# A change to a kernel

A Trainium2 kernel in raw Bass. Each change is traced through the code before it is run; then its result is given, and at the end why.

## The inputs

The reference program's inputs, by name, type and shape:

~~~text
L0_attn_hidden_states: float32 [8, 256, 256]
L0_attn_Wq: float32 [256, 256]
L0_attn_Wk: float32 [64, 256]
L0_attn_Wv: float32 [64, 256]
L0_attn_Wo: float32 [256, 256]
L0_ffn_gate_w: float32 [16, 256]
L0_ffn_expert_bias: float32 [16]
L0_ffn_w1: float32 [16, 256, 176]
L0_ffn_w2: float32 [16, 176, 256]
L0_ffn_w3: float32 [16, 256, 176]
L0_ffn_sw1: float32 [256, 352]
L0_ffn_sw2: float32 [352, 256]
L0_ffn_sw3: float32 [256, 352]
L0_c: float32 [8, 256]
L0_wmod: float32 [256, 1536]
~~~

## The kernel

This version passes the check below. Parts that the changes do not touch are left out, as marked.

~~~python
from contextlib import ExitStack
import math
import numpy as np
import concourse.bass as bass
from concourse import mybir
ALU = mybir.AluOpType
ACT = mybir.ActivationFunctionType
AX = mybir.AxisListType
F32 = mybir.dt.float32
F32R = mybir.dt.float32r
BF16 = mybir.dt.bfloat16
U32 = mybir.dt.uint32
I32 = mybir.dt.int32
P = 128
B, S, HID = 8, 256, 256
QT = S // P
NT = B * QT
KC = HID // P
H, KV, D = 8, 2, 32
REP = H // KV
QKV = (H + 2 * KV) * D
NG = H + 2 * KV
WINDOW = 64
SOFTCAP = 30.0
Q_SCALE = 256.0
THETA = 1000000.0
SCORE_TO_TANH = Q_SCALE / float(np.sqrt(np.float32(D))) / SOFTCAP
MASKED_P = float(np.exp(np.float32(-SOFTCAP)))
LN_EPS, QK_EPS = 1e-5, 1e-6
E, INTER, TOPK, G, TOPK_G = 16, 176, 4, 4, 2
EG = E // G
SHARED = 2
NE = E + SHARED
HA = 112
HB = INTER - HA
HW = INTER + HB
FAR = 1e30
W13, W2A, W2B = KC * 2 * INTER, HID, HID
O2A, O2B = W13, W13 + W2A
O13L, O2AL = W13 + W2A + W2B, 2 * W13 + W2A + W2B
RAW = W13 + W2A + W2B
WE = RAW + W13 + W2A
EARLY = 7
ROW = HID + 2 * E
CAP = P + NT * P
# ... lines 46 to 58 stand in the diff
K1, K0, SC = 128, 192, 320
PC = 384
def constants():
    inv = (1.0 / np.float32(THETA) ** (np.arange(0, D, 2, dtype=np.float32) / np.float32(D))).astype(np.float32)
    freqs = np.arange(S, dtype=np.float32)[:, None] * inv[None, :]
    cos, sin = np.cos(freqs).astype(np.float32), np.sin(freqs).astype(np.float32)
    rope = np.stack([np.concatenate([cos, cos], 1), np.concatenate([-sin, sin], 1)], 1)
    rope = rope.reshape(QT, P, 2, D).transpose(1, 2, 0, 3)
    lower = (np.arange(G)[None, :] < np.arange(G)[:, None]).astype(np.float32)
    key, col = np.arange(P)[:, None], np.arange(SC)[None, :]
    key, query = np.where(col < K1, key + P, key), np.where(col < K1, col + P, col - K1)
    allowed = (key <= query) & (key > query - WINDOW)
    p = np.arange(P)
    wide = lambda x: np.ascontiguousarray(np.broadcast_to(np.asarray(x, np.float32).reshape(1, -1), (P, np.size(x))))
    fill = P * np.arange(E)
    fill[0] = -1
    return {
        "mask": np.where(allowed, 0.0, -1e5).astype(np.float32),
        "rope": np.ascontiguousarray(rope),
        "ident": np.eye(P, dtype=np.float32),
        "before": (p[:, None] < p[None, :]).astype(np.float32),
        "small": np.concatenate([
            wide(lower),
            wide(np.arange(E)),
            wide(CAP * np.arange(E) + P),
            wide(fill),
            (TOPK * (np.arange(NT)[None, :] * P + p[:, None])).astype(np.float32),
            (TOPK * NT * P + np.arange(TILES)[None, :] * P + p[:, None]).astype(np.float32),
            p[:, None].astype(np.float32),
            (p[:, None] - P).astype(np.float32),
            (P * p[:, None]).astype(np.float32),
        ], 1),
    }
SMALL = {}
for _name, _n in (("lower", G * G), ("iota", E), ("base", E), ("fill", E), ("tok", NT), ("spare", TILES), ("row", 1), ("behind", 1), ("rows", 1)):
    SMALL[_name] = slice(sum(x.stop - x.start for x in SMALL.values()), sum(x.stop - x.start for x in SMALL.values()) + _n)
SMALL_N = sum(x.stop - x.start for x in SMALL.values())
GROUPS = [(0, 4), (4, 4), (8, 2), (10, 2), (12, 2), (14, 2)]
LAST = len(GROUPS) - 1
SPLIT_IN = {-1: (0, 1), 0: (2, 3), 1: (4, 5), 2: (6,)}
CHOSEN = {3: 0, 5: 1, 6: 2, 7: 3}
SENT = {4: (0, 1), 5: (2, 3), 6: (4, 5)}
TWO_HT, TWO_Y = 6, 3
ROUTE1 = ("sig biased gmax ggt geq geqm ggt rank gfar*2 maskg masked top*N idx*N idxf onehot picked pick cum*N "
          "wsel wsum*2 cw id2 id3 ids")
ROUTE2 = "place place_k slot_f slots"
TABLES = "edge upto count filled tiles origin upto_end end past origin mine own_row own_e cols*2 tables*3 pad masks"
WORKED = {}
_total = 1
for _m in range(len(GROUPS) + 1):
    for _step in (ROUTE1 + " " + ROUTE2 if _m <= LAST else TABLES).split():
# ... lines 110 to 113 left out
def build(nc, a, out):
    with ExitStack() as whole:
        def sb(name, shape, dt=F32, ctx=whole):
            return ctx.enter_context(nc.sbuf_tensor(name, shape, dt))
        def sem(name):
            return whole.enter_context(nc.semaphore(name))
        mod_rows = nc.dram_tensor("mod_rows", [B, 4, HID], F32, kind="Internal").ap()
        x1d = nc.dram_tensor("x1d", [NT, P, HID], F32, kind="Internal").ap()
        rows_d = nc.dram_tensor("rows_d", [SLOT_ROWS, ROW], F32, kind="Internal").ap()
        y_d = nc.dram_tensor("y_d", [Y_ROWS, HID], F32, kind="Internal").ap()
        hrow = sb("hrow", [P, NT, ROW])
        gate_t = hrow[:, :, HID:HID + E]
        ident = sb("ident", [P, P])
        slots = sb("slots", [P, NT, TOPK], U32)
        raw = sb("raw", [P, 2, RAW])
        shared = sb("w_shared", [P, SHARED, WE], F32R)
# ... lines 130 to 134 left out
        r = named({
            "small": sb("small", [P, SMALL_N]), "bias": sb("bias", [P, E]), "before": sb("before", [P, P], BF16),
            "ones": sb("ones", [P, P], BF16), "cum": sb("cum", [P, NT + 1, E], BF16), "slots": slots,
            "worked": sem("r_worked"), "small_in": sem("r_small_in"), "before_set": sem("r_before_set"), "ones_set": sem("r_ones_set"),
            "counted": sem("r_counted"), "placed": sem("r_placed"), "sent": [sem(f"r_sent{b}") for b in range(B)],
        })
        low = sb("w_low", [P, EARLY - SHARED, WE])
        stage = {n: nc.alloc_sbuf_tensor_at(f"w_stage{n}", [P, RAW], F32, offset=address(nc, low) + 4 * (n - SHARED) * WE)
                 for n in sorted(set(STAGED.values())) if n > 0}
        routed = nc.alloc_sbuf_tensor_at("w_routed", [P, E, WE], F32R, offset=address(nc, low))
        w = named({
            "raw": raw, "shared": shared, "routed": routed, "stage": stage,
            "raw_in": {place: sem(f"w_raw_in{j}") for j, place in enumerate(sorted(set(PLACE_OF.values())))},
            "high": sem("w_high"), "low_p": sem("w_low_p"), "low_d": sem("w_low_d"), "low_b": sem("w_low_b"),
        })
        attention(nc, a, out, mod_rows, x1d, rows_d, y_d, hrow, gate_t, ident, t, w, r)
def address(nc, tensor):
    return nc.lookup_mloc(tensor).addr
def home(w, n):
    return w.shared[:, n] if n < SHARED else w.routed[:, n - SHARED]
def unsplit(w, n):
    place = PLACE_OF[n]
    return w.raw[:, -1 - place] if place < 0 else w.stage[place][:]
def split_done(eng, w, n):
    eng.wait_ge(w.low_d if n in LOW_DVE else w.low_p, LOWS[n])
    eng.wait_ge(w.low_b, n + 1)
def load_raw(eng, a, w, n):
    if BEFORE[n] is not None:
        split_done(eng, w, BEFORE[n])
# ... lines 164 to 177 left out
def after(eng, sem, count):
    if not (isinstance(count, int) and count <= 0):
        eng.wait_ge(sem, count)
def attention(nc, a, out, mod_rows, x1d, rows_d, y_d, hrow, gate_t, ident, tab, w, r):
    with ExitStack() as ctx:
        def sb(name, shape, dt=F32):
            return ctx.enter_context(nc.sbuf_tensor(name, shape, dt))
        def sem(name):
            return ctx.enter_context(nc.semaphore(name))
# ... lines 187 to 221 left out
        assert 2 * REP * PC == KC * 6 * HID
# ... lines 223 to 232 left out
        gated, xhat2, scaled2, h2t = (late[:, j] for j in range(4))
# ... lines 234 to 240 left out
        behind = address(nc, w.routed) + 4 * E * WE
        sb("gap", [P, (behind - address(nc, placed)) // 4 - 2 * QT * E])
# ... lines 243 to 245 left out
        ht = sb("ht", [P, KC, S])
        hth = sb("hth", [P, KC, S], F32R)
        htl = sb("htl", [P, KC, S], F32R)
        rcos = sb("rcos", [P, QT, (H + KV) * D])
        g = scratch(sb, 2 * QT)
        sc_ps = ctx.enter_context(nc.psum_tensor("sc_ps", [P, REP, 512], F32))
# ... lines 252 to 254 left out
        s = named({n: sem(n) for n in (
# ... lines 256 to 260 left out
            "stats2_done mv2_done var2_eps rstd2_done xhat2_done scaled2_done h2_done h2_t h2t_done logits_mm gate_done").split()})
        LOADS = [range(0, 1), range(1, 2), range(2, 4), range(4, 6), range(6, 8)]
        x_in = [sem(f"x_in{j}") for j in range(len(LOADS))]
        mod_in = [sem(f"mod_in{p}") for p in range(2)]
        STATS = {-1: range(2, 5), 0: range(5, 8)}
        f = experts(nc, a, out, mod_rows, x1d, rows_d, y_d, hrow, ident, tab, w, r, g, sc_ps, qkv_ps, tp, pv, sem, s)
# ... lines 267 to 271 left out
        def _(sp):
# ... lines 273 to 279 left out
            def load_mod(b, p):
                if not (isinstance(b, int) and b < 2):
                    sp.wait_ge(s.h2_done, b - 1)
                src = mod_rows[bass.ds(b, 1), 0:3].rearrange("o r h -> o (r h)").to_broadcast([P, 3 * HID])
# ... lines 284 to 299 left out
            sp.dma_start(mod_rows.rearrange("b r h -> b (r h)"), rows.rearrange("b r h -> b (r h)")).then_inc(s.rows_stored, 16)
# ... lines 301 to 303 left out
            def store_x1(b):
                sp.wait_ge(s.x1_done, b + 1)
                sp.dma_start(x1d[b * QT:(b + 1) * QT].rearrange("t p h -> p t h"), x1[:, b * QT:(b + 1) * QT]).then_inc(s.written, 16)
# ... lines 307 to 310 left out
            for b in range(2, B):
                if b + 4 < EARLY + 2:
# ... lines 313 to 324 left out
        def _(pool):
# ... lines 326 to 334 left out
            def rotate_sin(b):
# ... lines 336 to 338 left out
                for t in range(QT):
                    src = qkv[:, b % 2, t, 0:(H + KV) * D].rearrange("p (g d) -> p g d", d=D)
                    dst = rsin[:, t].rearrange("p (g d) -> p g d", d=D)
                    for lo, frm in ((0, half), (half, 0)):
                        tab = rope[:, 1, t, lo:lo + half].unsqueeze(1).to_broadcast([P, H + KV, half])
                        pool.tensor_tensor(dst[:, :, lo:lo + half], src[:, :, frm:frm + half], tab, ALU.mult).then_inc(s.rsin_done, 1)
# ... lines 345 to 349 left out
            def normed_v(b, p):
                after(pool, s.pv_mm, 2 * b - 2)
                pool.wait_ge(s.rn_done, (b + 1) * QT)
                for t in range(QT):
                    pool.tensor_tensor(
                        v[:, p, t, :, 0:D], qkv[:, p, t, (H + KV) * D:].rearrange("p (g d) -> p g d", d=D),
                        rn[:, t * NG + H + KV:(t + 1) * NG].unsqueeze(2).to_broadcast([P, KV, D]), ALU.mult).then_inc(s.v_done, 1)
            def step(b, ahead, lead, here, lag):
# ... lines 358 to 364 left out
                if b in SENT:
                    for t in SENT[b][:-1]:
                        send_rows(pool, r, rows_d, hrow, t)
# ... lines 368 to 380 left out
                if b in SENT:
                    send_rows(pool, r, rows_d, hrow, SENT[b][-1])
# ... lines 383 to 385 left out
            def drain():
                for t in range(6, 10):
                    send_rows(pool, r, rows_d, hrow, t)
                second_rstd(B - 2)
                send_rows(pool, r, rows_d, hrow, 10)
                second_rstd(B - 1)
                for t in range(11, NT):
                    send_rows(pool, r, rows_d, hrow, t)
# ... lines 394 to 397 left out
        def _(act):
# ... lines 399 to 405 left out
            def modulated(b):
# ... lines 407 to 409 left out
                for c in range(KC):
                    scale, shift = (mod_cols[:, 2 * r + c, bass.ds(b, 1)] for r in (1, 0))
                    act.activation(ht[:, c], tp[:, c], ACT.Identity, scale=scale, bias=shift).then_inc(s.ht_done, 1)
                    act.activation(hth[:, c], tp[:, c], ACT.Identity, scale=scale, bias=shift).then_inc(s.hth_done, 1)
# ... lines 414 to 532 left out
        def _(dve):
# ... lines 534 to 537 left out
            dve.tensor_scalar(ct_tanh[:], ct_tanh[:], 0.5, 0.5, ALU.mult, ALU.add).then_inc(s.ct_silu_done, 1)
            dve.wait_ge(s.ct_silu_done, 1)
            dve.tensor_tensor(ct_silu[:], ct_tanh[:], ct[:], ALU.mult).then_inc(s.ct_silu_done, 1)
            def columns():
# ... lines 542 to 544 left out
                dve.tensor_scalar(mod_cols[:, 2:4], cols[:, 2:4], 1.0, None, ALU.add).then_inc(s.cols_done, 1)
            def layernorm1_stats(b):
# ... lines 547 to 555 left out
                dve.tensor_scalar(veps[:, part], mv[:, part, 1], LN_EPS, None, ALU.add).then_inc(s.var_eps, 1)
            def layernorm1_apply(b):
                after(dve, s.xhat_t, b)
                dve.wait_ge(s.rstd_done, b + 1)
                for t in range(QT):
                    dve.tensor_scalar(xhat[:, t], x1[:, bass.ds(b * 2 + t, 1)].rearrange("p o h -> p (o h)"), mv[:, b * QT + t, 0:1], rstd[:, b * QT + t:b * QT + t + 1],
                                      ALU.subtract, ALU.mult).then_inc(s.xhat_done, 1)
            def rotate_cos(b):
                dve.wait_ge(s.qkv_done, b + 1)
                for t in range(QT):
                    tab = rope[:, 0, t].unsqueeze(1).to_broadcast([P, H + KV, D])
                    dve.tensor_tensor(rcos[:, t].rearrange("p (g d) -> p g d", d=D), qkv[:, b % 2, t, 0:(H + KV) * D].rearrange("p (g d) -> p g d", d=D),
                                      tab, ALU.mult).then_inc(s.rcos_done, 1)
            def centre(b):
# ... lines 570 to 572 left out
                dve.tensor_tensor(qkv[:, b % 2, :, 0:(H + KV) * D], rcos[:], rsin[:], ALU.add).then_inc(s.rot_done, 1)
                dve.wait_ge(s.rot_done, b + 1)
                dve.tensor_reduce(sums[:], groups, AX.X, ALU.add).then_inc(s.sums_done, 1)
                dve.wait_ge(s.sums_done, b + 1)
                dve.scalar_tensor_tensor(out=groups, in0=sums[:].unsqueeze(2).to_broadcast([P, QT * NG, D]), scalar=-1.0 / D, in1=groups,
                                         op0=ALU.mult, op1=ALU.add).then_inc(s.centered, 1)
            def mean_square(b):
                dve.wait_ge(s.squared, b + 1)
                dve.tensor_reduce(sumsq[:], squares[:].rearrange("p t (g d) -> p (t g) d", d=D), AX.X, ALU.add).then_inc(s.sumsq_done, 1)
                dve.wait_ge(s.sumsq_done, b + 1)
                dve.tensor_scalar(meansq[:], sumsq[:], 1.0 / D, QK_EPS, ALU.mult, ALU.add).then_inc(s.rn_eps, 1)
            def normed_qk(b):
                after(dve, s.q_t, b)
                after(dve, s.k_t, b)
                for t in range(QT):
                    dve.wait_ge(s.rn_done, b * QT + t + 1)
                    for c in range(KV):
                        dve.tensor_scalar(kn[:, t, c], qkv[:, b % 2, t, (H + c) * D:(H + c + 1) * D].unsqueeze(1).to_broadcast([P, REP, D]),
                                          rn[:, t * NG + H + c:t * NG + H + c + 1], None, ALU.mult).then_inc(s.k_done, 1)
                    dve.tensor_tensor(qn[:, t].rearrange("p (g d) -> p g d", d=D), qkv[:, b % 2, t, 0:H * D].rearrange("p (g d) -> p g d", d=D),
                                      rn[:, t * NG:t * NG + H].unsqueeze(2).to_broadcast([P, H, D]), ALU.mult).then_inc(s.q_done, 1)
            def normalise(b, g):
# ... lines 595 to 602 left out
                dve.tensor_tensor(attn[:, :, g * REP * D:(g + 1) * REP * D].rearrange("p t (h d) -> p t h d", d=D), o[:, :, :, 0:D],
                                  rden[:].unsqueeze(3).to_broadcast([P, QT, REP, D]), ALU.mult).then_inc(s.attn_done, 1)
            def residual(b, p):
                dve.wait_ge(s.wo_mm, b + 1)
                dve.wait_ge(mod_in[p], 8 * (b - p) + 16)
                dve.tensor_tensor(gated, qkv_ps[:, 1].rearrange("p (t h) -> p t h", t=QT), mod[:, p, 0:1].to_broadcast([P, QT, HID]), ALU.mult)\
# ... lines 609 to 611 left out
                dve.tensor_tensor(x1_b, gated, x1_b, ALU.add).then_inc(s.x1_done, 1)
            def layernorm2(b):
# ... lines 614 to 622 left out
                dve.tensor_scalar(veps2[:], mv2[:, :, 1], LN_EPS, None, ALU.add).then_inc(s.var2_eps, 1)
            def normed2(b):
                after(dve, s.scaled2_done, b)
                dve.wait_ge(s.rstd2_done, b + 1)
                for t in range(QT):
                    dve.tensor_scalar(xhat2[:, t], x1[:, bass.ds(b * 2 + t, 1)].rearrange("p o h -> p (o h)"), mv2[:, t, 0:1], rstd2[:, t:t + 1],
                                      ALU.subtract, ALU.mult).then_inc(s.xhat2_done, 1)
            def modulate(b, p):
                dve.wait_ge(s.xhat2_done, (b + 1) * QT)
                dve.tensor_tensor(scaled2, xhat2, mod[:, p, 2:3].to_broadcast([P, QT, HID]), ALU.mult).then_inc(s.scaled2_done, 1)
                dve.wait_ge(s.scaled2_done, b + 1)
                dve.tensor_tensor(hrow[:, b * QT:(b + 1) * QT, 0:HID], scaled2, mod[:, p, 1:2].to_broadcast([P, QT, HID]), ALU.add).then_inc(s.h2_done, 1)
            def split_h(b):
# ... lines 636 to 638 left out
                dve.tensor_tensor(htl[:], ht[:], hth[:].bitcast(F32), ALU.subtract).then_inc(s.htl_done, 1)
            def step(b, ahead, lead, here, lag):
# ... lines 641 to 656 left out
                if b in CHOSEN:
                    dve.wait_ge(s.gate_done, b - 1)
                    choose(dve, r, g, hrow, CHOSEN[b])
# ... lines 660 to 672 left out
                if b == -1:
                    dve.wait_ge(s.rows_copied, 2)
                    dve.tensor_scalar(rows[:, 2], rows[:, 2], 1.0, None, ALU.add).then_inc(s.rows_done, 1)
                    gates = rows[:, 0:4:3]
                    dve.tensor_scalar(rows_neg, gates, -1.0, None, ALU.mult).then_inc(s.rows_gates, 1)
# ... lines 678 to 680 left out
                    dve.tensor_scalar(rows_sign, rows_sign, 2.0, -1.0, ALU.mult, ALU.add).then_inc(s.rows_gates, 1)
                    dve.wait_ge(s.rows_gates, 4)
                    dve.scalar_tensor_tensor(out=gates, in0=rows_neg, scalar=0.25, in1=rows_sign, op0=ALU.max, op1=ALU.mult).then_inc(s.rows_done, 1)
# ... lines 684 to 706 left out
            def drain(unit):
# ... lines 708 to 710 left out
                choose(dve, r, g, hrow, LAST - 2)
# ... lines 712 to 728 left out
                choose_groups(dve, r, g, hrow, LAST - 1)
# ... lines 730 to 732 left out
                choose_experts(dve, r, g, hrow, LAST - 1)
                unit(4)
                choose_weights(dve, r, g, hrow, LAST - 1)
# ... lines 736 to 739 left out
                choose_groups(dve, r, g, hrow, LAST)
                unit(6)
                choose_experts(dve, r, g, hrow, LAST)
                unit(7)
                choose_weights(dve, r, g, hrow, LAST)
# ... lines 745 to 756 left out
        def _(pe):
# ... lines 758 to 764 left out
            def split3(out_ap, xh, xl, wh, wl):
                n = len(xh)
                for k in range(n):
                    pe.matmul(out_ap, xh[k], wh[k], start=(k == 0), stop=False)
                    pe.matmul(out_ap, xh[k], wl[k], start=False, stop=False)
                    mm = pe.matmul(out_ap, xl[k], wh[k], start=False, stop=(k == n - 1))
# ... lines 771 to 784 left out
            def project(b):
# ... lines 786 to 792 left out
                for t in range(QT):
                    mm = split3(qkv_ps[:, t, 0:QKV], [hth[:, c, t * P:(t + 1) * P] for c in range(KC)], [htl[:, c, t * P:(t + 1) * P] for c in range(KC)],
# ... lines 795 to 832 left out
            def weigh(b, p, g):
# ... lines 834 to 847 left out
                pe.matmul(o[:, 0], masked[:], v[:, p, 1, g].unsqueeze(1).to_broadcast([P, REP, D + 1]), start=True, stop=False, skip_group_check=True)
# ... lines 849 to 854 left out
            def step(b, ahead, lead, here, lag):
# ... lines 856 to 899 left out
                if lag:
# ... lines 901 to 905 left out
                    for t in range(QT):
                        for c in range(KC):
                            mm = pe.transpose(tp[:, c, t * P:(t + 1) * P], hrow[:, (b - 1) * QT + t, c * P:(c + 1) * P], ident[:])
# ... lines 909 to 937 left out
            def turn_h2(b):
# ... lines 939 to 941 left out
                for t in range(QT):
                    for c in range(KC):
                        mm = pe.transpose(tp[:, c, t * P:(t + 1) * P], hrow[:, b * QT + t, c * P:(c + 1) * P], ident[:])
# ... lines 945 to 951 left out
            def drain(unit):
# ... lines 953 to 985 left out
                f.spread(pe)
# ... lines 987 to 991 left out
def scratch(alloc, n):
    return named({
        "sig": alloc("sig", [P, n, E], F32), "biased": alloc("biased", [P, n, E], F32), "gmax": alloc("gmax", [P, n, G], F32),
# ... lines 995 to 999 left out
        "place_k": alloc("place_k", [P, n, TOPK, E], F32), "slot_f": alloc("slot_f", [P, n, TOPK], F32),
# ... lines 1001 to 1003 left out
def choose(dve, r, g, hrow, m):
    choose_groups(dve, r, g, hrow, m)
    choose_experts(dve, r, g, hrow, m)
    choose_weights(dve, r, g, hrow, m)
def choose_groups(dve, r, g, hrow, m):
# ... lines 1009 to 1012 left out
    gate_t = hrow[:, here, HID:HID + E]
    n_gate = [P, n, G, G]
    dve.wait_ge(r.small_in, 48)
    dve.tensor_scalar(g.sig[:, 0:n], gate_t, 0.5, 0.5, ALU.mult, ALU.add).then_inc(r.worked, 1)
    dve.wait_ge(r.worked, at("sig"))
    dve.tensor_tensor(g.biased[:, 0:n], g.sig[:, 0:n], r.bias[:].unsqueeze(1).to_broadcast([P, n, E]), ALU.add).then_inc(r.worked, 1)
# ... lines 1019 to 1021 left out
    other, own = g.gmax[:, 0:n].unsqueeze(2).to_broadcast(n_gate), g.gmax[:, 0:n].unsqueeze(3).to_broadcast(n_gate)
# ... lines 1023 to 1026 left out
    dve.tensor_tensor(g.g_eq[:, 0:n], g.g_eq[:, 0:n], lower.unsqueeze(1).to_broadcast(n_gate), ALU.mult).then_inc(r.worked, 1)
    dve.wait_ge(r.worked, at("geqm"))
    dve.tensor_tensor(g.g_gt[:, 0:n], g.g_gt[:, 0:n], g.g_eq[:, 0:n], ALU.add).then_inc(r.worked, 1)
    dve.wait_ge(r.worked, at("ggt", 2))
    dve.tensor_reduce(g.rank[:, 0:n], g.g_gt[:, 0:n], AX.X, ALU.add).then_inc(r.worked, 1)
    dve.wait_ge(r.worked, at("rank"))
    dve.tensor_scalar(g.gfar[:, 0:n], g.rank[:, 0:n], float(TOPK_G), -FAR, ALU.is_ge, ALU.mult).then_inc(r.worked, 1)
    dve.tensor_scalar(g.rank[:, 0:n], g.rank[:, 0:n], float(TOPK_G), None, ALU.is_lt).then_inc(r.worked, 1)
    dve.wait_ge(r.worked, at("gfar", 2))
    spread = lambda x: x[:, 0:n].unsqueeze(3).to_broadcast([P, n, G, EG])
    b4 = g.biased[:, 0:n].rearrange("p t (g k) -> p t g k", g=G)
    dve.tensor_tensor(b4, b4, spread(g.rank), ALU.mult).then_inc(r.worked, 1)
    dve.wait_ge(r.worked, at("maskg"))
    dve.tensor_tensor(b4, b4, spread(g.gfar), ALU.add).then_inc(r.worked, 1)
    dve.wait_ge(r.worked, at("masked"))
def choose_experts(dve, r, g, hrow, m):
# ... lines 1043 to 1054 left out
    dve.tensor_tensor(g.onehot[:, 0:n], c("iota").unsqueeze(1).unsqueeze(1).to_broadcast(n_hot), g.idxf[:, 0:n].unsqueeze(3).to_broadcast(n_hot), ALU.is_equal).then_inc(r.worked, 1)
    dve.wait_ge(r.worked, at("onehot"))
    dve.tensor_reduce(g.picked[:, 0:n], g.onehot[:, 0:n].rearrange("p t k e -> p t e k"), AX.X, ALU.add).then_inc(r.worked, 1)
    dve.wait_ge(r.worked, at("picked"))
    dve.tensor_copy(g.pick[:, 0:n], g.picked[:, 0:n]).then_inc(r.worked, 1)
    for t in range(n):
        dve.tensor_tensor(r.cum[:, t0 + t + 1], r.cum[:, t0 + t], g.picked[:, t], ALU.add).then_inc(r.worked, 1)
        dve.wait_ge(r.worked, at("cum", t + 1))
def choose_weights(dve, r, g, hrow, m):
# ... lines 1064 to 1067 left out
    gate_t = hrow[:, here, HID:HID + E]
    dve.tensor_tensor(g.wsel[:, 0:n], g.picked[:, 0:n], g.sig[:, 0:n], ALU.mult).then_inc(r.worked, 1)
    dve.wait_ge(r.worked, at("wsel"))
    dve.tensor_reduce(g.wsum[:, 0:n], g.wsel[:, 0:n], AX.X, ALU.add).then_inc(r.worked, 1)
# ... lines 1072 to 1074 left out
    dve.tensor_tensor(gate_t, g.wsel[:, 0:n], g.wsum[:, 0:n].unsqueeze(2).to_broadcast([P, n, E]), ALU.mult).then_inc(r.worked, 1)
    dve.scalar_tensor_tensor(out=g.id2[:, 0:n], in0=g.onehot[:, 0:n, 2], scalar=2.0, in1=g.onehot[:, 0:n, 1], op0=ALU.mult, op1=ALU.add).then_inc(r.worked, 1)
    dve.wait_ge(r.worked, at("id2"))
    dve.scalar_tensor_tensor(out=g.id3[:, 0:n], in0=g.onehot[:, 0:n, 3], scalar=3.0, in1=g.id2[:, 0:n], op0=ALU.mult, op1=ALU.add).then_inc(r.worked, 1)
    dve.wait_ge(r.worked, at("id3"))
    dve.tensor_tensor(hrow[:, here, HID + E:ROW].bitcast(I32), g.id3[:, 0:n], c("tok")[:, here].unsqueeze(2).to_broadcast([P, n, E]), ALU.add).then_inc(r.worked, 1)
# ... lines 1081 to 1087 left out
def place_rows(dve, r, g, counted, m):
    t0, n = GROUPS[m]
    at = lambda name: WORKED[name, 1, m]
    dve.tensor_tensor(g.place[:, 0:n], counted[:, 0:n], constant(r, "base").unsqueeze(1).to_broadcast([P, n, E]), ALU.add).then_inc(r.worked, 1)
    dve.wait_ge(r.worked, at("place"))
    dve.tensor_tensor(g.place_k[:, 0:n], g.onehot[:, 0:n], g.place[:, 0:n].unsqueeze(2).to_broadcast([P, n, TOPK, E]), ALU.mult).then_inc(r.worked, 1)
    dve.wait_ge(r.worked, at("place_k"))
    dve.tensor_reduce(g.slot_f[:, 0:n], g.place_k[:, 0:n], AX.X, ALU.add).then_inc(r.worked, 1)
    dve.wait_ge(r.worked, at("slot_f"))
    dve.tensor_copy(r.slots[:, t0:t0 + n], g.slot_f[:, 0:n]).then_inc(r.worked, 1)
def send_rows(pool, r, rows_d, hrow, t):
    m = max(m for m in range(len(GROUPS)) if GROUPS[m][0] <= t)
    pool.wait_ge(r.worked, WORKED["slots", 1, m])
    for k in range(TOPK):
        pool.indirect_dma_start(rows_d, bass.IndirectOffsetOnAxis(ap=r.slots[:, t, k:k + 1], axis=0), hrow[:, t], None).then_inc(r.sent[t // QT], 16)
def experts(nc, a, out, mod_rows, x1d, rows_d, y_d, hrow, ident, tab, w, r, g, sc_ps, qkv_ps, tp, pv, sem, attn):
    XR, YR, XB, HB3 = 6, 3, 3, 2
    taken = [address(nc, w.routed) + 4 * E * WE]
    def sb(name, shape, dt=F32):
        at = taken[0]
        taken[0] += (math.prod(shape[1:]) * 4 + 31) // 32 * 32
        return nc.alloc_sbuf_tensor_at(name, shape, dt, offset=at)
    xh = sb("f_xh", [P, XB, KC, P], F32R)
    xl = sb("f_xl", [P, XB, KC, P], F32R)
    silu = sb("silu", [P, 2, INTER])
    hid = sb("hid", [P, HB3, HW])
    hth = sb("f_hth", [P, 2, 2, P], F32R)
    htl = sb("f_htl", [P, 2, 2, P], F32R)
    tables_at = taken[0]
    yout = sb("yout", [P, YR, HID])
    xin = sb("xin", [P, XR, ROW])
    to = sb("to", [P, TILES], I32)
    taken = [tables_at]
    within = lambda name, shape, dt: sb("l_" + name, shape, dt)
    upto = within("upto", [P, E, E], F32)
    count = within("count", [P, E], F32)
    filled = within("filled", [P, E, E], F32)
    tiles = within("tiles", [P, E], F32)
    origin = within("origin", [P, E], F32)
    upto_end = within("upto_end", [P, E, E], F32)
    end = within("end", [P, E], F32)
    past = within("past", [P, E + 1], F32)
    mine = within("mine", [P, E], F32)
    own_row = within("own_row", [P, E], F32)
    own_e = within("own_e", [P, E], F32)
    cols = within("cols", [P, 2], F32)
    first_row = within("first_row", [P, TILES], F32)
    assert taken[0] <= address(nc, g.sig)
    yt = nc.alloc_sbuf_tensor_at("yt", [P, NT, TOPK * HID], F32, offset=address(nc, w.routed))
    x1t = nc.alloc_sbuf_tensor_at("x1t", [P, NT, HID], F32, offset=address(nc, w.routed) + 4 * NT * TOPK * HID)
    gb = w.raw[:].rearrange("p a n -> p (a n)")[:, 0:B * HID].rearrange("p (b h) -> p b h", b=B)
    up = sc_ps[:, 0:2]
    xt_ps = qkv_ps[:, 0, 0:KC * P].rearrange("p (c q) -> p c q", c=KC)
    turned = [sc_ps[:, 2], tp[:].rearrange("p c q -> p (c q)")]
    results = [sc_ps[:, 3], qkv_ps[:, 1], pv[:]]
    counted = pv[:, 0:QT * E].rearrange("p (t e) -> p t e", e=E)
    totals = pv[:, QT * E:(QT + 1) * E]
    spread_ps = pv[:, P:P + 2 * TILES].rearrange("p (j i) -> p j i", j=2)
    def ht_bank(u):
        return (u - TWO_HT) % 2 if u >= TWO_HT else 0
    def y_bank(j):
        if j >= FIRST + TILES:
            return (j - FIRST - TILES) % 3
        return (j - TWO_Y) % 2 if j >= TWO_Y else 0
# ... lines 1152 to 1162 stand in the diff
    last = [first[j] + (SHARED if jobs[j][0] == "shared" else 1) - 1 for j in range(len(jobs))]
    N = len(units)
    COMBINE_AT = SHARED * FIRST + TILES + 6
    PUT = {}
    for t in range(FIRST, NT):
        PUT.setdefault(last[TILES + t] + 5, []).append(t)
    for t in range(FIRST):
        PUT.setdefault(COMBINE_AT + t, []).append(t)
    ORDER = [t for u in sorted(PUT) for t in PUT[u]]
    def starts(u):
        return 0 <= u < N and units[u][1] == 0
    def ends(u):
        return 0 <= u < N and last[units[u][0]] == u
    def store(sp, n, t):
        sp.wait_ge(s.stored, n + 1)
        sp.dma_start(out[t], x1t[:, t]).then_inc(out_sent, 16)
    def sync(sp):
        for n in range(EARLY + 2, NE):
            if n not in LOAD_AT.values():
                load_raw(sp, a, w, n)
        for b in range(B):
            sp.wait_ge(r.sent[b], 16 * TOPK * QT)
        sp.wait_ge(r.worked, WORKED["masks", 1, LAST + 1])
# ... lines 1186 to 1204 stand in the diff
    def gpsimd(pool):
        for i in range(TILES):
            pool.wait_ge(s.evac, FIRST + i + 1)
            pool.wait_ge(s.to, i + 1)
# ... lines 1209 to 1215 stand in the diff
    def scalar(act):
        def high_x(j):
            act.wait_ge(s.xt, j + 1)
            if j >= XB:
                act.wait_ge(s.up, last[j - XB] + 1)
            act.activation(xh[:, j % XB], xt_ps[:], ACT.Copy).then_inc(s.xh, 1)
        def gate(u):
            act.wait_ge(s.up, u + 1)
            after(act, s.hid, u - 1)
            act.activation(silu[:, u % 2], up[:, u % 2, 0:INTER], ACT.Silu).then_inc(s.silu, 1)
        def high(u):
            act.wait_ge(s.ht, u + 1)
            after(act, s.down, u - 1)
            act.activation(hth[:, u % 2].rearrange("p c q -> p (c q)"), turned[ht_bank(u)][:, 0:2 * P], ACT.Copy).then_inc(s.hth, 1)
        def evacuate(j):
            kind, t = jobs[j]
            act.wait_ge(s.down, last[j] + 1)
            if kind == "shared":
                act.wait_ge(r.sent[t // QT], 16 * TOPK * QT)
                act.activation(hrow[:, t, 0:HID], results[y_bank(j)][:, 0:HID], ACT.Copy).then_inc(s.evac, 1)
            else:
                if t >= YR:
                    act.wait_ge(y_sent[t % YR], 16 * (t // YR))
                act.activation(yout[:, t % YR], results[y_bank(j)][:, 0:HID], ACT.Copy).then_inc(s.evac, 1)
        def split_high(n):
            act.wait_ge(w.raw_in[PLACE_OF[n]], 16 * TURN[n])
            if GUEST[n] is not None:
                split_done(act, w, GUEST[n])
            act.activation(home(w, n)[:, 0:RAW], unsplit(w, n), ACT.Copy).then_inc(w.high, 1)
        def step(u):
            for n in range(EARLY, NE):
                if u == HIGH_AT[n]:
                    split_high(n)
            if u in LOAD_AT:
                load_raw(act, a, w, LOAD_AT[u])
            if starts(u + 2):
                high_x(units[u + 2][0])
            if ends(u - 4) and units[u - 4][0] < FIRST + TILES:
                evacuate(units[u - 4][0])
            if 0 <= u < N:
                gate(u)
# ... lines 1257 to 1279 stand in the diff
                combine(dve, t)
    def place_last(dve):
        dve.wait_ge(r.counted, LAST + 1)
        place_rows(dve, r, g, counted, LAST)
    at = lambda name, n=1: WORKED[name, n, LAST + 1]
    c = lambda name: constant(r, name)
    def count_tiles(dve):
        dve.memset(past[:, 0:1], 1.0).then_inc(r.worked, 1)
        n_e = [P, E, E]
        dve.tensor_tensor(upto[:], c("iota").unsqueeze(1).to_broadcast(n_e), c("iota").unsqueeze(2).to_broadcast(n_e), ALU.is_le).then_inc(r.worked, 1)
        dve.tensor_copy(count[:], totals).then_inc(r.worked, 1)
        dve.wait_ge(r.worked, at("count"))
        dve.tensor_tensor(filled[:], count[:].unsqueeze(2).to_broadcast(n_e), c("fill").unsqueeze(1).to_broadcast(n_e), ALU.is_gt).then_inc(r.worked, 1)
        dve.wait_ge(r.worked, at("filled"))
        dve.tensor_reduce(tiles[:], filled[:], AX.X, ALU.add).then_inc(r.worked, 1)
        dve.tensor_tensor(origin[:], count[:], c("base"), ALU.add).then_inc(r.worked, 1)
        dve.wait_ge(r.worked, at("tiles"))
        dve.tensor_tensor(upto_end[:], tiles[:].unsqueeze(1).to_broadcast(n_e), upto[:], ALU.mult).then_inc(r.worked, 1)
        dve.wait_ge(r.worked, at("upto_end"))
        dve.tensor_reduce(end[:], upto_end[:], AX.X, ALU.add).then_inc(r.worked, 1)
        dve.wait_ge(r.worked, at("end"))
        dve.tensor_scalar(past[:, 1:E + 1], end[:], c("row"), None, ALU.is_le).then_inc(r.worked, 1)
        dve.scalar_tensor_tensor(out=origin[:], in0=end[:], scalar=-float(P), in1=origin[:], op0=ALU.mult, op1=ALU.add).then_inc(r.worked, 1)
        dve.wait_ge(r.worked, at("past"))
        dve.tensor_tensor(mine[:], past[:, 0:E], past[:, 1:E + 1], ALU.subtract).then_inc(r.worked, 1)
        dve.wait_ge(r.worked, at("mine"))
        dve.scalar_tensor_tensor(out=own_row[:], in0=origin[:], scalar=c("rows"), in1=mine[:], op0=ALU.add, op1=ALU.mult).then_inc(r.worked, 1)
        dve.tensor_tensor(own_e[:], mine[:], c("iota"), ALU.mult).then_inc(r.worked, 1)
        dve.wait_ge(r.worked, at("own_e"))
        dve.tensor_reduce(cols[:, 0:1], own_row[:], AX.X, ALU.add).then_inc(r.worked, 1)
        dve.tensor_reduce(cols[:, 1:2], own_e[:], AX.X, ALU.add).then_inc(r.worked, 1)
    def tables(dve):
        dve.wait_ge(s.spread, 1)
        dve.tensor_copy(tab.row[:], spread_ps[0:1, 0]).then_inc(r.worked, 1)
        dve.tensor_copy(tab.expert[:], spread_ps[0:1, 1]).then_inc(r.worked, 1)
        dve.tensor_copy(first_row[:], spread_ps[:, 0]).then_inc(r.worked, 1)
        dve.wait_ge(r.worked, at("tables", 3))
        dve.scalar_tensor_tensor(out=first_row[:], in0=spread_ps[:, 1], scalar=float(CAP), in1=first_row[:], op0=ALU.mult, op1=ALU.subtract).then_inc(r.worked, 1)
        dve.wait_ge(r.worked, at("pad"))
        dve.scalar_tensor_tensor(out=tab.spare[:], in0=first_row[:], scalar=c("behind"), in1=c("spare"), op0=ALU.is_gt, op1=ALU.mult).then_inc(r.worked, 1)
    def vector(dve):
        def low_x(j):
            dve.wait_ge(s.xh, j + 1)
            dve.tensor_tensor(xl[:, j % XB], xt_ps[:], xh[:, j % XB].bitcast(F32), ALU.subtract).then_inc(s.xl, 1)
        def target(i):
            e = nc.values_load(tab.expert[0:1, i:i + 1], engines=[mybir.EngineType.DVE], min_val=0, max_val=E - 1,
                               skip_runtime_bounds_check_because="held to E - 1 when worked out")
            ids = xin[:, i % XR, bass.ds(e + (HID + E), 1)].bitcast(I32)
            dve.tensor_tensor(to[:, i:i + 1], ids, tab.spare[:, i:i + 1], ALU.bitwise_or).then_inc(s.to, 1)
            return xin[:, i % XR, bass.ds(e + HID, 1)]
        def hidden(u):
            j, _ = units[u]
            kind, i = jobs[j]
            if kind == "routed":
                dve.wait_ge(x_in[i % XR], 16 * (i // XR) + 16)
                weight = target(i)
            dve.wait_ge(s.silu, u + 1)
            after(dve, s.ht, u - 1)
            for to_cols, cols, done in ((slice(INTER, HW), slice(HA, INTER), s.dup), (slice(0, INTER), slice(0, INTER), s.hid)):
                y = up[:, u % 2, INTER + cols.start:INTER + cols.stop]
                if kind == "routed":
                    dve.scalar_tensor_tensor(out=hid[:, u % HB3, to_cols], in0=silu[:, u % 2, cols], scalar=weight, in1=y,
                                             op0=ALU.mult, op1=ALU.mult).then_inc(done, 1)
                else:
                    dve.tensor_tensor(hid[:, u % HB3, to_cols], silu[:, u % 2, cols], y, ALU.mult).then_inc(done, 1)
        def low(u):
            dve.wait_ge(s.hth, u + 1)
            dve.tensor_tensor(htl[:, u % 2].rearrange("p c q -> p (c q)"), turned[ht_bank(u)][:, 0:2 * P],
                              hth[:, u % 2].rearrange("p c q -> p (c q)").bitcast(F32), ALU.subtract).then_inc(s.htl, 1)
        def step(u):
            if starts(u + 2):
                low_x(units[u + 2][0])
            for n in range(EARLY, NE):
                if u == HIGH_AT[n] + 1:
                    if n in LOW_DVE:
                        split_low(dve, w, n)
                    split_low_b(dve, w, n)
            if 0 <= u < N:
# ... lines 1358 to 1363 stand in the diff
    def tensor(pe):
        held = {}
        def load_expert(u):
            kind, i = jobs[units[u][0]]
            if kind == "routed":
                held[u] = nc.values_load(tab.expert[0:1, i:i + 1], engines=[mybir.EngineType.PE], min_val=0, max_val=E - 1,
                                         skip_runtime_bounds_check_because="held to E - 1 when worked out")
        def weights(u):
            j, e = units[u]
            kind, i = jobs[j]
            if kind == "shared":
                return lambda rows, lo, hi: w.shared[0:rows, e, lo:hi]
            return lambda rows, lo, hi: w.routed[0:rows, bass.ds(held[u], 1), lo:hi].rearrange("p o n -> p (o n)")
        def turn_x(j):
            kind, i = jobs[j]
            if kind == "shared":
                src = hrow[:, i]
            else:
                pe.wait_ge(x_in[i % XR], 16 * (i // XR) + 16)
                src = xin[:, i % XR]
            after(pe, s.xl, j)
            for c in range(KC):
                mm = pe.transpose(xt_ps[:, c], src[:, c * P:(c + 1) * P], ident[:])
            mm.then_inc(s.xt, 1)
        def up_mm(u):
            j, _ = units[u]
            at = weights(u)
            pe.wait_ge(s.xl, j + 1)
            after(pe, s.hid, u - 1)
            if jobs[j][0] == "routed":
                n = min(jobs[j][1], E - 1) + SHARED + 1
                if n > EARLY:
                    split_done(pe, w, n - 1)
                    split_done(pe, w, n - 2)
            o = up[:, u % 2, 0:2 * INTER]
            for c in range(KC):
                wh, wl = at(P, c * 2 * INTER, (c + 1) * 2 * INTER), at(P, O13L + c * 2 * INTER, O13L + (c + 1) * 2 * INTER)
                pe.matmul(o, xh[:, j % XB, c], wh, start=(c == 0), stop=False)
                pe.matmul(o, xl[:, j % XB, c], wh, start=False, stop=False)
                mm = pe.matmul(o, xh[:, j % XB, c], wl, start=False, stop=(c == KC - 1))
            mm.then_inc(s.up, 1)
        def turn(u):
            pe.wait_ge(s.dup, u + 1)
            pe.wait_ge(s.hid, u + 1)
            after(pe, s.htl, same_before(ht_bank, u))
            to = turned[ht_bank(u)]
            pe.transpose(to[:, 0:P], hid[:, u % HB3, 0:P], ident[:])
            pe.transpose(to[:, P:2 * P], hid[:, u % HB3, HA:HW], ident[:]).then_inc(s.ht, 1)
        def down_mm(u):
# ... lines 1413 to 1415 left out
            pe.wait_ge(s.htl, u + 1)
            begin, end = first[j] == u, last[j] == u
            if begin:
                before = same_before(y_bank, j)
                after(pe, s.evac, min(before, FIRST + TILES))
                after(pe, s.taken, before - FIRST - TILES)
            o = results[y_bank(j)][:, 0:HID]
            pe.matmul(o, hth[0:HA, q, 0], at(HA, O2A, O2B), start=begin, stop=False)
            pe.matmul(o, htl[0:HA, q, 0], at(HA, O2A, O2B), start=False, stop=False)
            pe.matmul(o, hth[0:HA, q, 0], at(HA, O2AL, WE), start=False, stop=False)
            pe.matmul(o, hth[:, q, 1], at(P, O2B, RAW), start=False, stop=False)
            pe.matmul(o, htl[:, q, 1], at(P, O2B, RAW), start=False, stop=end and j < FIRST + TILES).then_inc(s.down, 1)
        def add_rows(t):
            pe.wait_ge(yt_in[t], 32)
            o = results[y_bank(TILES + t)][:, 0:HID]
            for k in range(TOPK):
                mm = pe.matmul(o, ident[:], yt[:, t, k * HID:(k + 1) * HID], start=False, stop=(k == TOPK - 1))
            mm.then_inc(s.total, 1)
        def step(u):
# ... lines 1435 to 1444 left out
            if ends(u - 5) and units[u - 5][0] >= FIRST + TILES:
# ... lines 1446 to 1451 left out
    def spread(pe):
        pe.wait_ge(r.worked, WORKED["cols", 2, LAST + 1])
        for j in range(2):
            mm = pe.matmul(spread_ps[:, j], cols[0:TILES, j:j + 1].to_broadcast([TILES, P]), ident[0:TILES, 0:TILES], start=True, stop=True)
        mm.then_inc(s.spread, 1)
    return named({"units": N, "sync": sync, "gpsimd": gpsimd, "scalar": scalar, "vector": vector, "tensor": tensor, "place_last": place_last,
                  "count_tiles": count_tiles, "tables": tables, "finish": finish, "count_last": count_last, "spread": spread})
def lay_out(i):
    f = {k: np.asarray(x) for k, x in i.items()}
    chunks = lambda w: np.ascontiguousarray(w.reshape(KC, P, -1).transpose(1, 0, 2))
    sh1 = f["L0_ffn_sw1"].reshape(HID, SHARED, INTER).transpose(1, 0, 2)
    sh3 = f["L0_ffn_sw3"].reshape(HID, SHARED, INTER).transpose(1, 0, 2)
    w1 = np.concatenate([sh1, f["L0_ffn_w1"]])
    w3 = np.concatenate([sh3, f["L0_ffn_w3"]])
    w2 = np.concatenate([f["L0_ffn_sw2"].reshape(SHARED, INTER, HID), f["L0_ffn_w2"]])
    w13 = np.concatenate([w1, w3], 2).reshape(NE, KC, P, 2 * INTER).transpose(0, 2, 1, 3).reshape(NE, P, W13)
    w2a = np.concatenate([w2[:, 0:HA], np.zeros((NE, P - HA, HID), np.float32)], 1)
# ... lines 1469 to 1481 left out
def kernel(**inputs):
# ... lines 1483 to 1486 left out
    for name, x in lay_out(inputs).items():
# ... lines 1488 to 1494 left out
~~~

## The check

Each version is built for the chip and then run in the instruction-level simulator with its race detector on. The run must end, and the outputs must be finite and agree with the reference within bounds. A version can fail by a data race, a semaphore race, a deadlock, NaN or inf, wrong values, a read of memory that it has not written, or a refusal by the build. The simulator fills memory that was never written with NaN and refuses most reads of bytes that still belong to an earlier tile.

## Change 1, to the kernel above

~~~diff
--- before.py
+++ after.py
@@ -46,13 +46,13 @@
 TILES = TOPK * NT + E
 SLOT_ROWS = E * CAP
 Y_ROWS = TOPK * NT * P + TILES * P
-FIRST = 8
+FIRST = 10
 STAGED = {9: 17, 10: 16, 11: 15, 12: 14, 15: 17, 16: -2, 17: -1}
 PLACE_OF = {n: STAGED.get(n, -1 - n % 2) for n in range(NE)}
 BEFORE = {n: max([m for m in range(n) if PLACE_OF[m] == PLACE_OF[n]], default=None) for n in range(NE)}
 GUEST = {n: max([m for m in range(n) if PLACE_OF[m] == n], default=None) for n in range(NE)}
 TURN = {n: 1 + sum(PLACE_OF[m] == PLACE_OF[n] for m in range(n)) for n in range(NE)}
-HIGH_AT = {n: 8 + 2 * (n - EARLY) for n in range(EARLY, NE)}
+HIGH_AT = {n: 10 + 2 * (n - EARLY) for n in range(EARLY, NE)}
 LOW_DVE = tuple(range(EARLY, NE))
 LOAD_AT = {HIGH_AT[BEFORE[n]] + 3: n for n in range(EARLY, NE) if BEFORE[n] in HIGH_AT}
 LOWS = {n: sum((m in LOW_DVE) == (n in LOW_DVE) for m in range(n + 1)) for n in range(NE)}
@@ -1152,11 +1152,18 @@
     def same_before(bank, n):
         return next((m + 1 for m in range(n - 1, -1, -1) if bank(m) == bank(n)), 0)
     s = named({n: sem("f_" + n) for n in (
-        "xt xh xl up silu hid dup ht hth htl down evac to total taken summed stored added1 added2 gated spread").split()})
+        "xt xh xl up silu hid dup ht hth htl down evac to total taken based stored added1 added2 spread").split()})
     x_in = [sem(f"f_x_in{j}") for j in range(XR)]
     y_sent = [sem(f"f_y_sent{j}") for j in range(YR)]
     yt_in = [sem(f"f_yt_in{t}") for t in range(NT)]
     gb_in, out_sent = sem("f_gb_in"), sem("f_out_sent")
+    assert FIRST % QT == 0
+    x1_in = [sem(f"f_x1_in{j}") for j in range(2)]
+    assert 2 * QT * HID * 4 <= address(nc, g.slot_f) - address(nc, g.sig)
+    x1b = nc.alloc_sbuf_tensor_at("x1b", [P, 2, QT, HID], F32, offset=address(nc, g.sig))
+    GATES_AT = 20
+    LOAD_X1_AT = {GATES_AT + 4 + 4 * b: b for b in range(FIRST // QT)}
+    BASE_AT = {SHARED * FIRST + GATES_AT + 4 + 2 * t: t for t in range(FIRST)}
     jobs = [("shared", t) for t in range(FIRST)] + [("routed", i) for i in range(TILES)] + [("shared", t) for t in range(FIRST, NT)]
     units = [(j, e) for j, (kind, _) in enumerate(jobs) for e in range(SHARED if kind == "shared" else 1)]
     first = [units.index((j, 0)) for j in range(len(jobs))]
@@ -1186,19 +1193,25 @@
         for i in range(TILES):
             if i >= XR:
                 sp.wait_ge(s.hid, first[FIRST + i - XR] + 1)
+            if i == GATES_AT:
+                for n in (NE - 2, NE - 1):
+                    split_done(sp, w, n)
+                for b in range(B):
+                    sp.dma_start(gb[:, b], mod_rows[b:b + 1, 3].to_broadcast([P, HID])).then_inc(gb_in, 16)
+            if i in LOAD_X1_AT:
+                b = LOAD_X1_AT[i]
+                after(sp, s.based, 2 * QT * (b - 1))
+                sp.dma_start(x1b[:, b % 2], x1d[b * QT:(b + 1) * QT].rearrange("t p h -> p t h")).then_inc(x1_in[b % 2], 16)
             row = nc.values_load(tab.row[0:1, i:i + 1], engines=[mybir.EngineType.SP], min_val=0, max_val=SLOT_ROWS - P,
                                  skip_runtime_bounds_check_because="sums of tiles stay inside the rows")
             sp.dma_start(xin[:, i % XR], rows_d[bass.ds(row, P)]).then_inc(x_in[i % XR], 16)
-        for n in (NE - 2, NE - 1):
-            split_done(sp, w, n)
-        for b in range(B):
-            sp.dma_start(gb[:, b], mod_rows[b:b + 1, 3].to_broadcast([P, HID])).then_inc(gb_in, 16)
         for j in range(YR):
             sp.wait_ge(y_sent[j], 16 * len(range(j, TILES, YR)))
         for t in ORDER:
             rows = y_d[t * P * TOPK:(t + 1) * P * TOPK].rearrange("(p k) h -> p (k h)", k=TOPK)
             sp.dma_start(yt[:, t], rows).then_inc(yt_in[t], 16)
-            sp.dma_start(x1t[:, t], x1d[t]).then_inc(yt_in[t], 16)
+            if t >= FIRST:
+                sp.dma_start(x1t[:, t], x1d[t]).then_inc(yt_in[t], 16)
         for n, t in enumerate(ORDER):
             store(sp, n, t)
         sp.wait_ge(out_sent, 16 * NT)
@@ -1209,7 +1222,7 @@
             pool.indirect_dma_start(y_d, bass.IndirectOffsetOnAxis(ap=to[:, i:i + 1], axis=0), yout[:, i % YR], None)\
                 .then_inc(y_sent[i % YR], 16)
         for t in range(FIRST):
-            pool.wait_ge(yt_in[t], 32)
+            pool.wait_ge(yt_in[t], 16)
             pool.tensor_tensor(yt[:, t, 0:2 * HID], yt[:, t, 0:2 * HID], yt[:, t, 2 * HID:4 * HID], ALU.add).then_inc(s.added1, 1)
             pool.wait_ge(s.added1, t + 1)
             pool.tensor_tensor(yt[:, t, 0:HID], yt[:, t, 0:HID], yt[:, t, HID:2 * HID], ALU.add).then_inc(s.added2, 1)
@@ -1257,23 +1270,26 @@
             if 0 <= u - 2 < N:
                 high(u - 2)
         return step
+    def base(dve, t):
+        dve.wait_ge(s.evac, t + 1)
+        dve.wait_ge(gb_in, 16 * B)
+        dve.tensor_tensor(hrow[:, t, 0:HID], hrow[:, t, 0:HID], gb[:, t // QT], ALU.mult).then_inc(s.based, 1)
+        dve.wait_ge(s.based, 2 * t + 1)
+        b = t // QT
+        dve.wait_ge(x1_in[b % 2], 16 * (b // 2 + 1))
+        dve.tensor_tensor(hrow[:, t, 0:HID], hrow[:, t, 0:HID], x1b[:, b % 2, t % QT], ALU.add).then_inc(s.based, 1)
     def combine(dve, t):
-        n = ORDER.index(t)
         if t < FIRST:
             dve.wait_ge(s.added2, t + 1)
-            total = yt[:, t, 0:HID]
-            dve.wait_ge(s.evac, t + 1)
-            dve.tensor_tensor(total, total, hrow[:, t, 0:HID], ALU.add).then_inc(s.summed, 1)
-            dve.wait_ge(s.summed, t + 1)
-            dve.wait_ge(gb_in, 16 * B)
-            dve.tensor_tensor(yt[:, t, HID:2 * HID], total, gb[:, t // QT], ALU.mult).then_inc(s.gated, 1)
-            dve.wait_ge(s.gated, t + 1)
+            dve.tensor_tensor(yt[:, t, HID:2 * HID], yt[:, t, 0:HID], gb[:, t // QT], ALU.mult).then_inc(s.based, 1)
+            dve.wait_ge(s.based, 2 * FIRST + t + 1)
+            dve.tensor_tensor(x1t[:, t], yt[:, t, HID:2 * HID], hrow[:, t, 0:HID], ALU.add).then_inc(s.stored, 1)
         else:
             dve.wait_ge(s.total, t - FIRST + 1)
             dve.wait_ge(gb_in, 16 * B)
             dve.tensor_tensor(yt[:, t, HID:2 * HID], results[y_bank(TILES + t)][:, 0:HID], gb[:, t // QT], ALU.mult).then_inc(s.taken, 1)
             dve.wait_ge(s.taken, t - FIRST + 1)
-        dve.tensor_tensor(x1t[:, t], yt[:, t, HID:2 * HID], x1t[:, t], ALU.add).then_inc(s.stored, 1)
+            dve.tensor_tensor(x1t[:, t], yt[:, t, HID:2 * HID], x1t[:, t], ALU.add).then_inc(s.stored, 1)
     def finish(dve):
         for u in range(N + 4, max(PUT) + 1):
             for t in PUT.get(u, []):
@@ -1358,6 +1374,8 @@
                 hidden(u)
             if 0 <= u - 2 < N:
                 low(u - 2)
+            if u in BASE_AT:
+                base(dve, BASE_AT[u])
             for t in PUT.get(u, []):
                 combine(dve, t)
         return step
~~~

### Trace

1. The diff, hunk by hunk.
- Constants: `FIRST` 8 to 10; `HIGH_AT` starts at 10.
- `experts` setup: semaphores `summed` and `gated` go, `based` and `x1_in[0..1]` come; `x1b` [P,2,2,256] F32 is laid at `address(nc, g.sig)`; `GATES_AT`, `LOAD_X1_AT`, `BASE_AT`.
- `sync`: `gb` loads move into the tile loop, `x1b` loads join it, `x1t` loads remain only for t >= 10.
- `gpsimd`: the `yt_in` wait drops from 32 to 16.
- `base` and `combine`: `hrow`, `gb`, `x1b`, `yt`, `x1t`, with `based` and `stored`.
- `step`: calls `base`.

2. Unit numbers. `TILES` = 80. Shared units are 0..19, routed 20..99, shared again 100..111, so N = 112. `COMBINE_AT` = 106. `PUT` holds t = 10..15 at 106, 108, ..., 116 and t = 0..9 at 106..115. `finish` covers range(116, 117), which takes t = 15. `ORDER` and the calls to `combine` use the same lists, so `stored` counts as `store` expects.

3. Weight splits. Expert n = 17 is needed by routed i = 15, unit 35; `HIGH_AT[17]` = 30 and its low part is at DVE step 31. `LOAD_AT` = {13: 13, 15: 17, 17: 15, 25: 16}, each after the low split of the previous occupant (n = 7 at 11, 8 at 13, 9 at 15, 13 at 23). This closes with more slack than before.

4. Is `gb` written over raw weights still in use? `gb` takes 2048 of the 2432 floats of `w.raw`. The last users of its two halves are n = 16 (place -2) and n = 17 (place -1). SP runs `split_done` for both before the DMAs. At i = 20 it already waited `s.hid` >= 35, and the splits sit at DVE steps 29 and 31, so nothing hangs. Closed.

5. `x1b` protocol. Loads are at i = 24, 28, 32, 36, 40 for b = 0..4. For b = 2, `after(sp, s.based, 4)` needs t = 0 and 1 finished, two increments each; they have read slot 0 and waited `x1_in[0]` >= 16. For b = 4 the wait is 12, which is t = 0..5. The two DMAs on one semaphore are thereby never both in flight.
Can SP and DVE wait on each other? At i = 32 SP needs `base(1)` at step 46; that step needs `hidden(46)` (tile 26) and `low_x(48)` (tile 28), both issued. At i = 40 it needs step 54, so tiles 34 and 36. No cycle.

6. `base` and `combine`. `BASE_AT` = 44, 46, ..., 62. `evac` for t = 9 is at ACT step 23, after `r.sent[4]`, so the senders have finished reading `hrow`. Each `base` pair is separated by `based` >= 2t + 1. `combine` for t < 10 waits `based` >= 21 + t, above the 20 increments from `base`. Same-engine ordering is therefore explicit, which the Trainium skill's VectorE page demands: the drain alone does not make a read-after-write safe.
`x1t[:, t]` lies over routed weights; its write follows `added2`, `yt_in` and the `y_sent` waits, hence the routed matmuls. One DMA posts `yt_in[t]` for t < 10, so 16 is the full count; t >= 10 still gets 32. The lines that wait on `s.written` for `x1d` are left out and not judged.

7. Who else owns the bytes under `x1b`? The new assert compares 4096 B only with the distance from `g.sig` to `g.slot_f`. The scratch fields before `slot_f` come to about 5000 B, so it should hold. The `g` contents are dead, because SP waits for the `masks` count of `r.worked`. That leaves the `f` buffers laid down from `behind`: xh 3072, xl 3072, silu 1408, hid 2880, hth 2048, htl 2048, so `tables_at` = behind + 14528. Then yout is +14528..17600, xin +17600..24512, `to` to +24832. The assert `taken[0] <= address(nc, g.sig)` comes after `taken = [tables_at]`, so it covers only the tables, ending at +18496. It says nothing about `xin`.

8. Where is `g.sig`? It is at least behind + 18496. The printed `whole` tensors before `low` are hrow 18432, ident 512, slots 256, raw 9728, shared 17408, small about 672, bias 64, before 256, ones 256, cum 544: 48128 B, plus the hidden table tensors (about 960). With routed's 139264 B, behind is about 188350, and `to` ends near 213180. The Trainium skill's SBUF page gives about 208 KiB usable, 212992 B; the hidden tensors make the sum uncertain by a few hundred bytes, but the `f` buffers plainly reach about the top. `g` is at least 4.5 KiB and must also end at or below the top, so `g.sig` falls around 206850..208300.

9. Does that meet `xin`? `xin` would span about 205950..212860, six slots of 1152 B. The first half of `x1b` (2048 B) from `g.sig` then falls within slots 0 to 3, and always takes in slot 2's opening part or more of slots 1 and 2. At i = 24 SP has waited `hid` only for unit 38, tile 18, slot 0. Slots 1 and 2 hold tiles 19 and 20, whose gate columns and ids may be unread by `hidden` and `target`. No line orders the `x1b` DMA against those DVE reads, nor against the `xin` DMAs for tiles 25 and 26 issued right after. Lines 243 to 245, which fix `g.sig` exactly, are left out: only if they hold over 16 KiB does `g` clear `xin`.

10. Weighing. Waits, counts and the new sequence close. The riskiest new access is the `x1b` DMA over `g.sig`, whose only guard is toward `slot_f`; the byte count places it inside the live `xin` ring. If so, the unordered accesses would be reported before any wrong value reaches an output. The forecast is a data race, with a pass left open should the hidden allocations push `g` past `xin`.

Verdict before the run: it fails with a data race (chance of passing: 39 in 100).

### Result

The version failed with a data race.

~~~text
RaceCondition: Single-core race (core 0)
READ(xin_61) without proper synchronization with prior op WRITE(x1b_78) that updates f_x1_in0 to 16, but this READ only waited on f_x1_in0 >= 0. The prior op is SDMA packets on HWDGE queue of SP (qSPDynamicHW) engines 0,1,2,3,4,5,6,7,8,9,10,11,12,13,14,15 (#93 on engine 0).
Prior Instruction I-408 :  SP DMACopy wait:S[f_hid]>=39 out=[dt.float32@x1b_78_set:[[1024, 128], [256, 2], [1, 256]]] in=[dt.float32@x1d_set:[[256, 128], [32768, 2], [1, 256]]] queue=qSPDynamicHW mode=Copy oob_is_err=True cce_op=AluOpType.bypass single_packet=False ant_dge_precooked=True  update:S[f_x1_in0]+=16
Current Instruction I-5167 : DVE TensorTensor out=[dt.int32@to_62_set+19:[[80, 128], [1, 1]]] in=[dt.int32@xin_61_set:R[DVE_tmp_5172][[1728, 128], [1, 1]], dt.int32@tab_spare_set+19:[[80, 128], [1, 1]]] op=AluOpType.bitwise_or  update:S[f_to]++1
~~~

## Trying a fix

Steps 7 to 9 of the trace found this: I-408 waits `f_hid` >= 39 and writes `x1b` at `g.sig`, while I-5167, `target(19)`, still reads slot 1 of `xin`. A repair needs bytes outside the live ring; the tail of `w.raw` behind `gb` holds one tile, guarded by the existing `split_done`.

~~~diff
--- before.py
+++ after.py
@@ -1159,10 +1159,10 @@
     gb_in, out_sent = sem("f_gb_in"), sem("f_out_sent")
     assert FIRST % QT == 0
-    x1_in = [sem(f"f_x1_in{j}") for j in range(2)]
-    assert 2 * QT * HID * 4 <= address(nc, g.slot_f) - address(nc, g.sig)
-    x1b = nc.alloc_sbuf_tensor_at("x1b", [P, 2, QT, HID], F32, offset=address(nc, g.sig))
+    x1_in = sem("f_x1_in")
+    assert (B + 1) * HID <= 2 * RAW
+    x1b = w.raw[:].rearrange("p a n -> p (a n)")[:, B * HID:(B + 1) * HID]
     GATES_AT = 20
-    LOAD_X1_AT = {GATES_AT + 4 + 4 * b: b for b in range(FIRST // QT)}
-    BASE_AT = {SHARED * FIRST + GATES_AT + 4 + 2 * t: t for t in range(FIRST)}
+    LOAD_X1_AT = {GATES_AT + 6 + 4 * t: t for t in range(FIRST)}
+    BASE_AT = {SHARED * FIRST + GATES_AT + 4 + 4 * t: t for t in range(FIRST)}
     jobs = [("shared", t) for t in range(FIRST)] + [("routed", i) for i in range(TILES)] + [("shared", t) for t in range(FIRST, NT)]
     units = [(j, e) for j, (kind, _) in enumerate(jobs) for e in range(SHARED if kind == "shared" else 1)]
@@ -1200,7 +1200,7 @@
                     sp.dma_start(gb[:, b], mod_rows[b:b + 1, 3].to_broadcast([P, HID])).then_inc(gb_in, 16)
             if i in LOAD_X1_AT:
-                b = LOAD_X1_AT[i]
-                after(sp, s.based, 2 * QT * (b - 1))
-                sp.dma_start(x1b[:, b % 2], x1d[b * QT:(b + 1) * QT].rearrange("t p h -> p t h")).then_inc(x1_in[b % 2], 16)
+                t = LOAD_X1_AT[i]
+                after(sp, s.based, 2 * t)
+                sp.dma_start(x1b, x1d[t]).then_inc(x1_in, 16)
             row = nc.values_load(tab.row[0:1, i:i + 1], engines=[mybir.EngineType.SP], min_val=0, max_val=SLOT_ROWS - P,
                                  skip_runtime_bounds_check_because="sums of tiles stay inside the rows")
@@ -1276,7 +1276,6 @@
         dve.tensor_tensor(hrow[:, t, 0:HID], hrow[:, t, 0:HID], gb[:, t // QT], ALU.mult).then_inc(s.based, 1)
         dve.wait_ge(s.based, 2 * t + 1)
-        b = t // QT
-        dve.wait_ge(x1_in[b % 2], 16 * (b // 2 + 1))
-        dve.tensor_tensor(hrow[:, t, 0:HID], hrow[:, t, 0:HID], x1b[:, b % 2, t % QT], ALU.add).then_inc(s.based, 1)
+        dve.wait_ge(x1_in, 16 * (t + 1))
+        dve.tensor_tensor(hrow[:, t, 0:HID], hrow[:, t, 0:HID], x1b, ALU.add).then_inc(s.based, 1)
     def combine(dve, t):
         if t < FIRST:
~~~

`x1b` becomes floats 2048 to 2303 of the 2432 in `w.raw`, apart from `gb` and `xin`. Load t waits `based` >= 2t, so one tile at a time is in flight. Load t stands at i = 26 + 4t; the preceding `base` at step 40 + 4t needs tiles already issued, and its own `base` is at 44 + 4t, so no cycle is seen. The last base is at 80, before 106. Left-out waits for `x1d`, or a fault at the combines, remain the risk. Chance of passing: 84 in 100.

The patched version passed the check.

The run confirms the new place, the counts and the order in the simulator; the patched version was not run on a chip. The patch cures the fault. It gives up the double buffer and the two-tile loads: ten one-tile loads through one slot replace five, and the last `base` moves from step 62 to 80. That the preceding `base` "needs tiles already issued" leaned on the left-out lines 1435 to 1444. `assert FIRST % QT == 0` no longer serves `x1b`.

## Why change 1 failed

The deciding rule is that two accesses to the same bytes, at least one of them a write, by engines or DMAs that run independently must be ordered, here by a semaphore wait; the message applies it, and the Trainium skill's architecture page calls unsynchronised access a real hazard. Before the change `xin` already lay over bytes of `g`, but `g` was dead once the tile loop ran, and each `xin` slot was refilled only behind `s.hid`. A chip could be harmed too: residual rows could replace ids, weights or activations.

The trace in hindsight. Step 9 decided it, with steps 7 and 8, and the result settles the doubt about the left-out lines 243 to 245.

Step 3 is false in its list: it gives "15: 17" in `LOAD_AT` and stops at four entries; the code gives {13: 13, 15: 14, 17: 15, 25: 16, 27: 17}.

Step 7 is false in its byte counts: `HB3` is 2, so `hid` takes 1920 bytes, not 2880, and every later offset is 960 bytes too high. `tables_at` is `behind` + 13568, the tables end at +17536, `xin` spans +16640 to +23552 and `to` ends at +23872. Steps 8 and 9 carry the error: the assert puts `g.sig` at least 17536 past `behind`, not 18496, and the span of `xin` and the slots placed in it are shifted. The overlap stands.

Step 9's "over 16 KiB" is false: ht, hth, htl and rcos take 8704 bytes, so 23552 - 8704 = 14848 bytes in those lines would clear `xin`.

Step 8's address rests on a guess of about 960 bytes for hidden tensors. Without them `behind` is at least 187392. The build passed the assert, so `g` needs at least 4160 bytes through `slot_f`. If the top is about 208 KiB, `g.sig` is at most about 21,300 past `behind`, and overlap with `xin` was certain.

To carry over. When a change reuses a dead scratch region by address, list every other tensor laid over that whole range by fixed offset, and check what orders its live accesses against the new write; an assert on the scratch's own length does not cover them.
